# A change to a kernel

A Trainium2 kernel in raw Bass. Each change is traced through the code before it is run; then its result is given, and at the end why.

## The inputs

From the reference program:

~~~python
kernel_name = 'mk_vit_tower_d2_tok_img768_r4_74bfb1'
~~~

The reference program's inputs, by name, type and shape:

~~~text
x: float32 [64, 3, 224, 224]
L0_tok_W: float32 [192, 768]
L0_tok_b: float32 [192]
L0_tok_class_token: float32 [1, 192]
L0_tok_pos_embed: float32 [197, 192]
L0_attn_W: float32 [3, 192, 192]
L0_ffn_Wg: float32 [3, 192]
L0_ffn_W1: float32 [3, 192, 768]
L0_ffn_b1: float32 [3, 768]
L0_ffn_W2: float32 [3, 768, 192]
L0_ffn_b2: float32 [3, 192]
L1_attn_w_qkv: float32 [576, 192]
L1_attn_w_proj: float32 [192, 192]
L1_attn_b_proj: float32 [192]
L1_ffn_fc1_w: float32 [768, 192]
L1_ffn_fc1_b: float32 [768]
L1_ffn_fc2_w: float32 [192, 768]
L1_ffn_fc2_b: float32 [192]
L1_ffn_gate_pair: float32 [6, 2, 192]
L1_ffn_atom_in_w: float32 [5, 768, 192]
L1_ffn_atom_in_b: float32 [5, 768]
L1_ffn_atom_out_w: float32 [5, 192, 768]
L1_ffn_atom_out_b: float32 [5, 192]
L1_ffn_balance_bias: float32 [6, 2]
~~~

## The kernel

This version passes the check below. Parts that the changes do not touch are left out, as marked.

~~~python
from contextlib import ExitStack
# ... lines 2 to 7 stand in the diff
AX = mybir.AxisListType.X
IMAGES, CHANNELS, SIDE = 64, 3, 224
GRID = 14
PS = SIDE // GRID
D = 192
F = 768
SEQ = GRID * GRID + 1
R = 99
T = 2
SP_ = R * T
KC = 96
NK = D // KC
HC = F // 128
TOKK = CHANNELS * PS * PS // 128
HEADS, HD = 12, 16
GROUPS = HEADS // 4
EXPERTS = 3
NCLS, ATOMS = 6, 5
EPS = 1e-5
# ... lines 27 to 34 stand in the diff
    for k in range(n):
        order.append((STAGES[k], 0, 0))
# ... lines 37 to 43 stand in the diff
               balance, out, scratch):
    with ExitStack() as ctx:
        def sb(name, shape, dt=F32, stack=ctx):
            return stack.enter_context(nc.sbuf_tensor(name, shape, dt))
        def sem(name):
            return ctx.enter_context(nc.semaphore(name))
        def both(name):
            return [sem(f"{name}_{p}") for p in range(2)]
# ... lines 52 to 57 stand in the diff
        tok_wT = sb("tok_wT", [128, TOKK, D])
        qk_fold = sb("qk_fold", [KC, NK, D])
        attn_wv = sb("attn_wv", [KC, NK, D])
        wgT = sb("wgT", [KC, NK, EXPERTS])
        qk_wT = sb("qk_wT", [KC, NK, 2 * HEADS * 32])
# ... lines 63 to 65 left out
        fc1_wT = sb("fc1_wT", [KC, NK, HC, 128])
        fc1_bc = sb("fc1_bc", [128, HC])
        fc2_wT = sb("fc2_wT", [128, HC, D])
        fc2_brow = sb("fc2_brow", [1, D])
        atom_brow = sb("atom_brow", [1, ATOMS, D])
        atom_bc = sb("atom_bc", [128, ATOMS, HC])
        with ExitStack() as early:
# ... lines 73 to 75 left out
            qkv_n = sb("qkv_n", [KC, 6, D], stack=early)
            proj_n = sb("proj_n", [KC, NK, HEADS, 32], stack=early)
            fc1_n = sb("fc1_n", [128, HC, D], stack=early)
# ... lines 79 to 86 stand in the diff
            xin = sb("xin", [XROWS, PS, SIDE], stack=loop)
            xg = sb("xg", [XROWS, GRID, PS * PS], stack=loop)
            xT = sb("xT", [128, 2 * XROWS * GRID + 4], stack=loop)
# ... lines 90 to 94 left out
            xnT = two("xnT", [KC, NK, SP_])
            gT = two("gT", [KC, NK, SP_])
            vals = two("vals", [R, T, D + 16])
# ... lines 98 to 104 stand in the diff
            lexp = two("lexp", [R, EXPERTS])
            lsum = two("lsum", [R, 1])
            linv = two("linv", [R, 1])
            ltop = two("ltop", [R, 1])
            weight = two("weight", [R, 1])
            below = two("below", [R, 2])
            expert = two("expert", [1, 1], I32)
            w1_sb = two("w1_sb", [KC, NK, F])
# ... lines 113 to 127 stand in the diff
        gbias = sb("gbias", [IMAGES, 2 * NCLS])
        prod = sb("prod", [IMAGES, 2 * NCLS, D])
# ... lines 130 to 133 left out
        coef = sb("coef", [IMAGES, NCLS, 2])
        atom_inT = [sb(f"atom_inT{a}", [KC, NK, HC, 128]) for a in range(2)]
# ... lines 136 to 143 stand in the diff
        consts, zeros = sem("consts"), sem("zeros")
        w_turned, w_placed = sem("w_turned"), sem("w_placed")
        x_loaded, x_regrouped, x_turned = sem("x_loaded"), sem("x_regrouped"), sem("x_turned")
        x_placed_v, x_placed_a = sem("x_placed_v"), sem("x_placed_a")
        tok_done, h_ready = both("tok_done"), both("h_ready")
        stats_ready, moments_ready = both("stats_ready"), both("moments_ready")
        eps_added, rstd_ready = both("eps_added"), both("rstd_ready")
        xn_ready, xn_turned, xnT_ready = both("xn_ready"), both("xn_turned"), both("xnT_ready")
        g_done, g_ready, v_done, v_ready = both("g_done"), both("g_ready"), both("v_done"), both("v_ready")
        s0_done, nmax0_ready, p0_ready = both("s0_done"), both("nmax0_ready"), both("p0_ready")
        p0_turned, p0T_ready, inv0_ready, o0_done = (both("p0_turned"), both("p0T_ready"),
                                                     both("inv0_ready"), both("o0_done"))
        xsum_ready, logit_done, logit_ready = both("xsum_ready"), both("logit_done"), both("logit_ready")
        nlmax_ready, lexp_ready, below_ready = both("nlmax_ready"), both("lexp_ready"), both("below_ready")
# ... lines 158 to 167 stand in the diff
        c_turned, c_placed, a_hid, a_gelu = sem("c_turned"), sem("c_placed"), sem("a_hid"), sem("a_gelu")
        cand_done, cls_step, cls_pool, cls_exp = (sem("cand_done"), sem("cls_step"), sem("cls_pool"),
# ... lines 170 to 182 left out
        for w in range(2):
            for k in range(NK):
                turns.append(([attn_n[:, w, j, k * KC:(k + 1) * KC] for j in range(NK)], qkT[:, w, k, :], None))
        ATTN_TURNS = len(turns)
        turns.append(([wg_n[:, k * KC:(k + 1) * KC] for k in range(NK)],
# ... lines 188 to 194 stand in the diff
        for g in range(GROUPS):
            turns.append(([proj_n[:, k, 4 * g:4 * g + 4, :].rearrange("p h d -> p (h d)") for k in range(NK)],
# ... lines 197 to 203 left out
        def route(c, r):
# ... lines 205 to 223 left out
        def x_tile(u):
            hh, q = divmod(u, 3)
            lo, hi = PX[q]
            dst = xT[:, hh * XROWS * GRID:(hh + 1) * XROWS * GRID].rearrange("p (r x) -> p x r", x=GRID)
# ... lines 228 to 245 left out
        def _(sp):
# ... lines 247 to 252 left out
            sp.dma_start(pos_b[0:R - 1, 1, :], pos[R:SEQ, :]).then_inc(ld_tok, 16)
            sp.dma_start(pos_b[R - 1:R, 0, :], pos[0:1, :]).then_inc(ld_tok, 16)
            sp.dma_start(row_add[0:R - 1, 0, :], tok_b.unsqueeze(0).broadcast_to([R - 1, D])).then_inc(ld_tok, 16)
            sp.dma_start(row_add[0:R - 1, 1, :], tok_b.unsqueeze(0).broadcast_to([R - 1, D])).then_inc(ld_tok, 16)
# ... lines 257 to 259 left out
            for k in range(NK):
                sp.dma_start(proj_n[:, k, :, 0:HD],
                             w_proj[k * KC:(k + 1) * KC, :].rearrange("p (h d) -> p h d", d=HD)).then_inc(ld_late, 16)
            sp.dma_start(proj_brow[:], b_proj.unsqueeze(0)).then_inc(ld_late, 16)
            sp.dma_start(fc1_n[:], fc1_w.rearrange("(p c) d -> p c d", c=HC)).then_inc(ld_late, 16)
            sp.dma_start(fc1_bc[:], fc1_b.rearrange("(p c) -> p c", c=HC)).then_inc(ld_late, 16)
            sp.dma_start(fc2_n[:], fc2_w.rearrange("(k p) f -> p k f", k=NK)).then_inc(ld_late, 16)
            sp.dma_start(fc2_brow[:], fc2_b.unsqueeze(0)).then_inc(ld_late, 16)
# ... lines 268 to 274 stand in the diff
                if name == "x" and not (isinstance(it, int) and it == PAIRS - 1):
                    sp.wait_ge(x_regrouped, 3 * it + 3)
                    sp.dma_start(xin[:], x_rows[bass.ds((it + 1) * XROWS, XROWS)]).then_inc(x_loaded, 16)
                if name == "route":
# ... lines 279 to 281 left out
                    sp.dma_start(w1_sb[p][:], w1[bass.ds(e, 1)].rearrange("o (k p) f -> (o p) k f", k=NK)
                                 ).then_inc(experts_loaded[p], 16)
                    sp.dma_start(w2_sb[p][:], w2[bass.ds(e, 1)].rearrange("o (p c) d -> (o p) c d", c=HC)
                                 ).then_inc(experts_loaded[p], 16)
# ... lines 286 to 299 stand in the diff
                                 y[p][NCLS - 1:R - 1, 0, :]).then_inc(stored[p], 16)
                    sp.dma_start(out[bass.ds(img, 1), R:SEQ].rearrange("o s d -> (o s) d"),
                                 y[p][0:R - 1, 1, :]).then_inc(stored[p], 16)
            run_stages(sp, stages, peel_last=True)
            for p in range(2):
# ... lines 305 to 310 stand in the diff
            sp.dma_start(gbias[:], balance.rearrange("n r -> (n r)").unsqueeze(0)
                         .broadcast_to([IMAGES, 2 * NCLS])).then_inc(ld_cls, 16)
# ... lines 313 to 316 left out
        def _(pool):
            g = nc.gpsimd
            g.memset(ident[:], 0.0).then_inc(consts, 1)
# ... lines 320 to 325 left out
            g.tensor_scalar(not_cls[:], ident[0:R, R - 1:R], -1.0, 1.0, ALU.mult, ALU.add).then_inc(consts, 1)
            pool.wait_ge(consts, 4)
            def regroup(it):
# ... lines 329 to 332 left out
                for lo, hi in PX:
                    dst = xg[:, lo:hi, :].rearrange("p x (i j) -> p i x j", j=PS)
                    src = xin[:, :, lo * PS:hi * PS].rearrange("p i (x j) -> p i x j", j=PS)
# ... lines 336 to 355 stand in the diff
        @block.tensor
        def _(pe):
            t_ = nc.tensor
            def turn(ins, dst, sem_):
# ... lines 360 to 382 left out
            def patches(p, t):
                for k in range(TOKK):
                    c, hh = k // 2, k % 2
                    at = (hh * XROWS + (p * CHANNELS + c) * GRID) * GRID + t * (R - 1)
                    yield xT[:, at:at + R], tok_wT[:, k, :]
            def accumulate(dst, pairs):
                pairs = list(pairs)
                for j, (a, b) in enumerate(pairs):
                    last = t_.matmul(dst, a, b, start=(j == 0), stop=(j == len(pairs) - 1))
                return last
            def turn_tokens(p, it, n, b):
                pe.wait_ge(xn_ready[p], 4 * it + n)
                for k in range(NK):
                    for t in range(T):
                        last = t_.transpose(b[0:KC, k * SP_ + t * R:k * SP_ + (t + 1) * R],
                                            hx[p][:, 1, t, k * KC:(k + 1) * KC], ident[0:R, 0:R])
                last.then_inc(xn_turned[p], 1)
            def values(p, it, b, w):
                for t in range(T):
# ... lines 402 to 423 stand in the diff
                    for u in range(6):
                        hh, q = divmod(u, 3)
                        if u >= 3:
                            pe.wait_ge(x_placed_v if u % 2 else x_placed_a, 3 * it + (u - 3) // 2 + 1)
                        if hh == 0:
                            pe.wait_ge(x_regrouped, 3 * it + q + 1)
                        for j, px in enumerate(range(*PX[q])):
                            src = xg[:, px, hh * 128:(hh + 1) * 128]
# ... lines 432 to 445 stand in the diff
                        last = accumulate(b[2][0:KC, m * SP_:(m + 1) * SP_],
                                          [(qk_fold[:, k, m * KC:(m + 1) * KC], xnT[p][:, k, :]) for k in range(NK)])
# ... lines 448 to 462 left out
                elif name == "o0":
                    pe.wait_ge(p0T_ready[p], it + 1)
# ... lines 465 to 471 stand in the diff
                    pe.wait_ge(xsum_ready[p], it + 1)
# ... lines 473 to 484 stand in the diff
                            last = accumulate(b[1 + j][:, (m % 2) * SP_:(m % 2 + 1) * SP_],
# ... lines 486 to 527 stand in the diff
                        last = accumulate(b[0][0:R, t * D:(t + 1) * D],
# ... lines 529 to 539 stand in the diff
            pe.wait_ge(ld_atoms, 16 * (2 + 2 * ATOMS))
            pe.wait_ge(cls_ready, 1)
# ... lines 542 to 546 left out
            for a in range(ATOMS):
# ... lines 548 to 553 left out
                for c in range(HC):
# ... lines 555 to 557 left out
                    dst = all_banks[2 + u % 2][:, 0:w].rearrange("p (n b) -> p n b", b=IMAGES)
# ... lines 559 to 561 left out
            for c in range(NCLS):
                if c >= 2:
                    pe.wait_ge(combined, 2 * c - 2)
                for r in range(2):
                    src, col, dst = route(c, r)
# ... lines 567 to 571 left out
        def _(dve):
            v = nc.vector
            v.memset(pos_b[:], 0.0)
            v.memset(row_add[:], 0.0)
            v.memset(proj_n[:], 0.0).then_inc(zeros, 1)
# ... lines 577 to 584 stand in the diff
                dve.sem_inc(cls_stored[p], 32)
                dve.sem_inc(stored[p], 32)
# ... lines 587 to 598 stand in the diff
                    v.tensor_scalar(dst, src, f, None, ALU.mult).then_inc(w_placed, 1)
            for m in range(NK):
                dve.wait_ge(w_turned, len(turns) + m + 1)
                v.tensor_scalar(qk_fold[:, m, :], all_banks[m][0:KC, 0:D], D ** -0.5, None,
                                ALU.mult).then_inc(w_placed, 1)
            v.tensor_tensor(pos_b[:], pos_b[:], row_add[:], ALU.add).then_inc(w_placed, 1)
            dve.wait_ge(w_placed, len(turns) + NK + 1)
            def layer_norm(p, it, n):
                h, xn = hx[p][:, 0, :, :], hx[p][:, 1, :, :]
                dve.wait_ge(h_ready[p], 4 * it + n)
                for t in range(T):
                    last = v.bn_stats(stats[p][:, t, :], h[:, t, :])
                last.then_inc(stats_ready[p], 1)
                dve.wait_ge(stats_ready[p], 4 * it + n)
                dve.nop(nofuse=True)
                for t in range(T):
                    last = v.bn_aggr(moments[p][:, t, :], stats[p][:, t, :])
                last.then_inc(moments_ready[p], 1)
                dve.wait_ge(rstd_ready[p], 4 * it + n)
                for t in range(T):
# ... lines 619 to 627 stand in the diff
                if name == "x":
                    for u in range(0, 6, 2):
# ... lines 630 to 636 stand in the diff
                    dve.wait_ge(cls_stored[p], 32 * it + 32)
# ... lines 638 to 652 stand in the diff
                    dve.wait_ge(o0_done[p], it + 1)
# ... lines 654 to 659 left out
                elif name == "route":
                    dve.wait_ge(xnT_ready[p], 4 * it + 2)
                    v.tensor_reduce(xsum[p][:], xnT[p][:, :, 0:SEQ], AX, ALU.add).then_inc(xsum_ready[p], 1)
                    dve.wait_ge(logit_done[p], it + 1)
                    v.tensor_scalar(logit[p][:], b[1][0:R, 0:EXPERTS], 1.0 / SEQ, None, ALU.mult).then_inc(logit_ready[p], 1)
                    dve.wait_ge(logit_ready[p], it + 1)
                    v.tensor_reduce(nlmax[p][:], logit[p][:], AX, ALU.max, negate=True).then_inc(nlmax_ready[p], 1)
# ... lines 667 to 670 left out
                    v.scalar_tensor_tensor(out=expert[p][:], in0=below[p][0:1, 1:2], scalar=1.0,
                                           in1=below[p][0:1, 0:1], op0=ALU.add, op1=ALU.mult).then_inc(expert_ready[p], 1)
                    dve.wait_ge(lexp_ready[p], it + 1)
                    v.tensor_reduce(ltop[p][:], lexp[p][:], AX, ALU.max)
# ... lines 675 to 706 stand in the diff
                                    ALU.add).then_inc(out_ready[p], 1)
            run_stages(dve, stages)
            for p in range(2):
                dve.wait_ge(out_ready[p], PAIRS)
                dve.wait_ge(stored[p], 32 * PAIRS + 32)
                dve.wait_ge(cls_stored[p], 32 * PAIRS + 32)
            v.memset(half[:], 0.5).then_inc(cls_ready, 1)
            for n, (ins, dst) in enumerate(cls_turns + [job for jobs in atom_turns for job in jobs]):
                dve.wait_ge(c_turned, n + 1)
                a, job = divmod(n - len(cls_turns), len(atom_turns[0]))
                if a >= 2 and job == 0:
                    dve.wait_ge(a_hid, (a - 1) * HC)
                v.tensor_copy(dst, all_banks[n % 2][0:ins[0].shape[1], 0:width(ins)]).then_inc(c_placed, 1)
# ... lines 720 to 767 left out
        def _(act):
            s_ = nc.scalar
            def softmax_weights(dst, src, nmax, total):
                for t in range(T):
                    last = s_.activation(dst[:, t, 0:SEQ], src[0:R, t * SP_:t * SP_ + SEQ], ACT.Exp,
                                         bias=nmax[:, t:t + 1], scale=1.0, accum_out=total[:, t:t + 1])
                return last
            def stages(name, p, it):
                b = bank[p]
                if name == "x":
                    for u in range(1, 6, 2):
                        act.wait_ge(x_turned, 6 * it + u + 1)
                        dst, src = x_tile(u)
                        s_.activation(dst, src, ACT.Copy).then_inc(x_placed_a, 1)
                elif name == "q0":
                    act.wait_ge(g_done[p], it + 1)
                    s_.activation(gT[p][:].rearrange("p k s -> p (k s)"), b[2][0:KC, 0:NK * SP_],
                                  ACT.Copy).then_inc(g_ready[p], 1)
                    act.wait_ge(v_done[p], 2 * it + 1)
                    s_.activation(vals[p][:, :, 0:D], b[3][0:R, 0:T * D].rearrange("p (t d) -> p t d", t=T),
                                  ACT.Copy).then_inc(v_ready[p], 1)
                elif name == "s0":
                    act.wait_ge(nmax0_ready[p], it + 1)
                    softmax_weights(probs0[p], b[0], nmax0[p], sum0[p]).then_inc(p0_ready[p], 1)
                elif name == "route":
# ... lines 793 to 822 stand in the diff
                act.wait_ge(a_hid, u + 1)
                n = atom_hid[a].shape[2]
                s_.activation(atom_hid[a][:, c, :, :], all_banks[2 + u % 2][:, 0:n * IMAGES]
                              .rearrange("p (n b) -> p n b", b=IMAGES), ACT.Gelu,
                              bias=atom_bc[:, a, c:c + 1], scale=1.0).then_inc(a_gelu, 1)
            act.wait_ge(cls_step, SHIFT_STEP)
            s_.activation(small[:, 2, :], small[:, 1, :], ACT.Exp).then_inc(cls_exp, 1)
# ... lines 830 to 834 left out
def kernel(**inputs):
# ... lines 836 to 841 left out
    for name in _INS:
        a = _np.ascontiguousarray(inputs[name])
        arrays[f"in_{name}_dram"] = a
        args.append(nc.dram_tensor(f"in_{name}_dram", a.shape, _mybir.dt.from_np(a.dtype), kind="ExternalInput").ap())
# ... lines 846 to 850 left out
~~~

## The check

Each version is built for the chip and then run in the instruction-level simulator with its race detector on. The run must end, and the outputs must be finite and agree with the reference within bounds. A version can fail by a data race, a semaphore race, a deadlock, NaN or inf, wrong values, a read of memory that it has not written, or a refusal by the build. The simulator fills memory that was never written with NaN and refuses most reads of bytes that still belong to an earlier tile.

## Change 1, to the kernel above

~~~diff
--- before.py
+++ after.py
@@ -2,6 +2,7 @@
 import concourse.bass as bass
 from concourse import mybir
 F32 = mybir.dt.float32
+F32R = mybir.dt.float32r
 I32 = mybir.dt.int32
 ALU = mybir.AluOpType
 ACT = mybir.ActivationFunctionType
@@ -27,8 +28,12 @@
 PAIRS = IMAGES // 2
 XROWS = 2 * CHANNELS * GRID
 PX = [(0, 5), (5, 10), (10, 14)]
-STAGES = (["tok", "ln1", "q0", "s0", "p0", "o0", "ln2", "route", "hid0", "out0", "ln3", "qkv"]
-          + [("head", s) for s in range(HEADS + 3)] + ["proj", "ln4", "hid1", "out1"])
+RING = 6
+STAGES = (["tok0", "tok1", "norm1", "turn1", "q0", "s0", "idle", "p0", "o0", "norm2", "turn2", "route"]
+          + ["idle"] * 4 + ["hid0_0", "hid0_1", "hid0_2", "out0_0", "out0_1", "norm3", "turn3", "qk1", "v1"]
+          + [("max", j) for j in range(HEADS // 2)] + ["maxT"]
+          + [("att", s) for s in range(HEADS + 2)]
+          + ["proj", "norm4", "turn4", "hid1_0", "hid1_1", "hid1_2", "out1_0", "out1_1"])
 def merged_order(lag):
     n = len(STAGES)
     order = [("x", 0, 0)]
@@ -37,7 +42,8 @@
         j = (k - lag) % n
         order.append((STAGES[j], 1, 0 if k >= lag else 1))
     return order
-LAG = 15
+LAG = 22
+TURN_BANK = {1: 1, 2: 3, 3: 0, 4: 1}
 ORDER = merged_order(LAG)
 def vit_kernel(nc, x, tok_w, tok_b, cls_tok, pos, attn_w, wg, w1, b1, w2, b2, w_qkv, w_proj, b_proj,
                fc1_w, fc1_b, fc2_w, fc2_b, gate_pair, atom_in_w, atom_in_b, atom_out_w, atom_out_b,
@@ -52,6 +58,9 @@
         ident = sb("ident", [128, 128])
         ones = sb("ones", [1, 128])
         not_cls = sb("not_cls", [R, 1])
+        ones32 = sb("ones32", [R, 32])
+        rest_factor = sb("rest_factor", [128, 1])
+        select = sb("select", [HEADS, HEADS, R], F32R)
         minus_half = sb("minus_half", [128, T])
         eps = sb("eps", [128, T])
         pos_b = sb("pos_b", [R, T, D])
@@ -79,8 +88,8 @@
             fc2_n = sb("fc2_n", [KC, NK, F], stack=early)
             wg_n = sb("wg_n", [EXPERTS, D], stack=early)
             row_add = sb("row_add", [R, T, D], stack=early)
-        atom_in_n = [sb(f"atom_in_n{a}", [128, HC, D]) for a in range(ATOMS)]
-        atom_out_n = [sb(f"atom_out_n{a}", [KC, NK, F]) for a in range(ATOMS)]
+        atom_in_n = [sb(f"atom_in_n{a}", [128, HC, D]) for a in range(ATOMS - 1)]
+        atom_out_n = [sb(f"atom_out_n{a}", [KC, NK, F]) for a in range(ATOMS - 1)]
         with ExitStack() as loop:
             def two(name, shape, dt=F32):
                 return [sb(f"{name}{p}", shape, dt, loop) for p in range(2)]
@@ -98,7 +107,6 @@
             nmax0 = two("nmax0", [R, T])
             sum0 = two("sum0", [R, T])
             inv0 = two("inv0", [R, T])
-            turned = two("turned", [R, 2, T, SP_])
             xsum = two("xsum", [KC, NK])
             logit = two("logit", [R, EXPERTS])
             nlmax = two("nlmax", [R, 1])
@@ -113,15 +121,20 @@
             w2_sb = two("w2_sb", [128, HC, D])
             b1_sb = two("b1_sb", [128, HC])
             b2_sb = two("b2_sb", [1, D])
-            hidT = two("hidT", [128, HC, SP_])
-            qkh = two("qkh", [128, 2 * GROUPS, SP_])
-            nmax1 = two("nmax1", [R, HEADS, T])
-            sum1 = two("sum1", [R, HEADS, T])
-            inv1 = two("inv1", [R, HEADS, T])
-            probs1 = two("probs1", [R, 3, T, SP_])
-            probs0 = [probs1[p][:, 0, :, :] for p in range(2)]
+            with ExitStack() as hid:
+                hidT = [sb(f"hidT{p}", [128, HC, SP_], stack=hid) for p in range(2)]
+            hi = two("hi", [128, 2 * GROUPS, SP_], F32R)
+            rest = two("rest", [128, 2 * GROUPS, SP_], F32R)
+            nmax1 = two("nmax1", [R, T, HEADS])
+            nmaxT = two("nmaxT", [HEADS, SP_], F32R)
+            probs = two("probs", [R, RING, T, SP_])
+            inv1 = two("inv1", [128, SP_])
+            probs0 = [probs[p][:, 0, :, :] for p in range(2)]
+            turned = [probs[p][:, 1, :, :] for p in range(2)]
             headT = two("headT", [128, GROUPS, SP_])
             y = two("y", [R, T, D])
+        atom_in_n.append(sb(f"atom_in_n{ATOMS - 1}", [128, HC, D]))
+        atom_out_n.append(sb(f"atom_out_n{ATOMS - 1}", [KC, NK, F]))
         cls = sb("cls", [IMAGES, NCLS, 2, D])
         clsT = sb("clsT", [KC, NK, NCLS, IMAGES])
         gate = sb("gate", [IMAGES, 2 * NCLS, D])
@@ -136,8 +149,8 @@
         atom_outT = [sb(f"atom_outT{a}", [128, HC, D]) for a in range(ATOMS)]
         atom_hid = [sb(f"atom_hid{a}", [128, HC, 2 if a < 3 else 3, IMAGES]) for a in range(ATOMS)]
         half = sb("half", [IMAGES, 3 * NCLS])
-        bank = [[ctx.enter_context(nc.psum_tensor(f"bank{p}{k}", [128, 512], F32)) for k in range(4)]
-                for p in range(2)]
+        banks = [ctx.enter_context(nc.psum_tensor(f"banks{p}", [128, 4, 512], F32)) for p in range(2)]
+        bank = [[banks[p][:, k, :] for k in range(4)] for p in range(2)]
         all_banks = bank[0] + bank[1]
         ld_tok, ld_attn, ld_late, ld_cls = sem("ld_tok"), sem("ld_attn"), sem("ld_late"), sem("ld_cls")
         ld_atoms = sem("ld_atoms")
@@ -158,10 +171,10 @@
         expert_ready, experts_loaded = both("expert_ready"), both("experts_loaded")
         lparts_ready, weight_ready = both("lparts_ready"), both("weight_ready")
         hid_done, hid_ready, y_done = both("hid_done"), both("hid_ready"), both("y_done")
-        qk_done, qk_ready = both("qk_done"), both("qk_ready")
-        s1_done, nmax1_ready, p1_ready = both("s1_done"), both("nmax1_ready"), both("p1_ready")
-        inv1_ready, p1_normed = both("inv1_ready"), both("p1_normed")
-        p1_turned, p1T_ready = both("p1_turned"), both("p1T_ready")
+        qk_done, hi_ready, rest_ready = both("qk_done"), both("hi_ready"), both("rest_ready")
+        s1_done, nmax1_ready = both("s1_done"), both("nmax1_ready")
+        nmax_turned, nmaxT_ready = both("nmax_turned"), both("nmaxT_ready")
+        st_done, p1_ready, inv1_ready = both("st_done"), both("p1_ready"), both("inv1_ready")
         heads_done, heads_ready, proj_done = both("heads_done"), both("heads_ready"), both("proj_done")
         out_ready = both("out_ready")
         cls_stored, stored = both("cls_stored"), both("stored")
@@ -188,7 +201,7 @@
                       wgT[:, :, :].rearrange("p k e -> p (k e)"), None))
         for e in range(4):
             for k in range(NK):
-                dst = qk_wT[:, k, e * 6 * 32:(e + 1) * 6 * 32].rearrange("p (h d) -> p h d", d=32)[:, :, 0:HD]
+                dst = qk_wT[:, k, e * 6 * 32:(e + 1) * 6 * 32].rearrange("p (h r d) -> p h r d", d=HD, r=2)
                 turns.append(([qkv_n[:, e, k * KC:(k + 1) * KC]], dst, HD ** -0.5 if e < 2 else None))
         for k in range(NK):
             turns.append(([qkv_n[:, e, k * KC:(k + 1) * KC] for e in (4, 5)], v_wT[:, k, :], None))
@@ -268,7 +281,7 @@
             sp.dma_start(atom_brow[:], atom_out_b.unsqueeze(0)).then_inc(ld_atoms, 16)
             sp.dma_start(atom_bc[:], atom_in_b.rearrange("a (p c) -> p a c", c=HC)).then_inc(ld_atoms, 16)
             sp.wait_ge(w_placed, len(turns) + NK + 1)
-            for a in range(ATOMS):
+            for a in range(ATOMS - 1):
                 sp.dma_start(atom_in_n[a][:], atom_in_w[a].rearrange("(p c) d -> p c d", c=HC)).then_inc(ld_atoms, 16)
                 sp.dma_start(atom_out_n[a][:], atom_out_w[a].rearrange("(k p) f -> p k f", k=NK)).then_inc(ld_atoms, 16)
             def stages(name, p, it):
@@ -286,14 +299,14 @@
                     sp.dma_start(b1_sb[p][:], b1[bass.ds(e, 1)].rearrange("o (p c) -> (o p) c", c=HC)
                                  ).then_inc(experts_loaded[p], 16)
                     sp.dma_start(b2_sb[p][:], b2[bass.ds(e, 1)]).then_inc(experts_loaded[p], 16)
-                if name == "ln4":
+                if name == "norm4":
                     sp.wait_ge(xn_ready[p], 4 * it + 4)
                     img = 2 * it + p
                     sp.dma_start(scratch[bass.ds(img, 1), 1:NCLS].rearrange("o n k d -> (o n) k d"),
                                  hx[p][0:NCLS - 1, :, 0, :]).then_inc(cls_stored[p], 16)
                     sp.dma_start(scratch[bass.ds(img, 1), 0:1].rearrange("o n k d -> (o n) k d"),
                                  hx[p][R - 1:R, :, 0, :]).then_inc(cls_stored[p], 16)
-                if name == "out1":
+                if name == "out1_1":
                     sp.wait_ge(out_ready[p], it + 1)
                     img = 2 * it + p
                     sp.dma_start(out[bass.ds(img, 1), NCLS:R].rearrange("o s d -> (o s) d"),
@@ -305,6 +318,9 @@
                 sp.wait_ge(cls_stored[p], 32 * PAIRS + 32)
                 sp.wait_ge(stored[p], 32 * PAIRS + 32)
             sp.wait_ge(cls_ready, 1)
+            a = ATOMS - 1
+            sp.dma_start(atom_in_n[a][:], atom_in_w[a].rearrange("(p c) d -> p c d", c=HC)).then_inc(ld_atoms, 16)
+            sp.dma_start(atom_out_n[a][:], atom_out_w[a].rearrange("(k p) f -> p k f", k=NK)).then_inc(ld_atoms, 16)
             sp.dma_start(cls[:], scratch).then_inc(ld_cls, 16)
             sp.dma_start(gate[:], gate_pair.rearrange("n r d -> (n r) d").unsqueeze(0)
                          .broadcast_to([IMAGES, 2 * NCLS, D])).then_inc(ld_cls, 16)
@@ -336,20 +352,14 @@
                     g.tensor_copy(dst, src).then_inc(x_regrouped, 1)
             regroup(0)
             def stages(name, p, it):
-                if name == "tok" and p == 1 and not (isinstance(it, int) and it == PAIRS - 1):
+                if name == "tok0" and p == 1 and not (isinstance(it, int) and it == PAIRS - 1):
                     regroup(it + 1)
-                if name in ("ln1", "ln2", "ln3", "ln4"):
-                    n = 4 * it + int(name[2])
+                if name[:4] == "norm":
+                    n = 4 * it + int(name[4])
                     pool.wait_ge(moments_ready[p], n)
                     g.tensor_tensor(var_eps[p][:], moments[p][:, :, 1], eps[0:R, 0:T], ALU.add).then_inc(eps_added[p], 1)
                     pool.wait_ge(eps_added[p], n)
                     g.tensor_tensor(rstd[p][:], var_eps[p][:], minus_half[0:R, 0:T], ALU.pow).then_inc(rstd_ready[p], 1)
-                if name[0] == "head" and 1 <= name[1] <= HEADS:
-                    s = name[1] - 1
-                    pool.wait_ge(inv1_ready[p], HEADS * it + s + 1)
-                    w = probs1[p][:, s % 3, :, :]
-                    g.tensor_tensor(w, w, inv1[p][:, s, :].unsqueeze(2).broadcast_to([R, T, SP_]),
-                                    ALU.mult).then_inc(p1_normed[p], 1)
             run_stages(pool, stages, peel_last=True)
             pool.wait_ge(cls_step, 4)
             g.tensor_tensor(norms[:], sumsq[:], half[:], ALU.pow).then_inc(cls_pool, 1)
@@ -402,22 +412,21 @@
                     last = accumulate(b[0:R, t * D:(t + 1) * D],
                                       [(xnT[p][:, k, t * R:(t + 1) * R], w[:, k, :]) for k in range(NK)])
                 last.then_inc(v_done[p], 1)
-            def hidden(p, w):
-                for j in range(HC // 2):
-                    for c in (2 * j, 2 * j + 1):
-                        last = accumulate(bank[p][j][:, (c % 2) * SP_:(c % 2 + 1) * SP_],
-                                          [(w(k, c), xnT[p][:, k, :]) for k in range(NK)])
-                    last.then_inc(hid_done[p], 1)
-            def hid_out(p, it, n, w, brow):
+            def hidden(p, j, w):
+                for c in (2 * j, 2 * j + 1):
+                    last = accumulate(bank[p][j][:, (c % 2) * SP_:(c % 2 + 1) * SP_],
+                                      [(w(k, c), xnT[p][:, k, :]) for k in range(NK)])
+                last.then_inc(hid_done[p], 1)
+            def hid_out(p, it, n, t, w, brow):
                 b = bank[p][3]
-                for t in range(T):
-                    for c in range(HC):
-                        if t == 0 and c % 2 == 0:
-                            pe.wait_ge(hid_ready[p], 6 * it + 3 * n + c // 2 + 1)
-                        t_.matmul(b[0:R, t * D:(t + 1) * D], hidT[p][:, c, t * R:(t + 1) * R], w[:, c, :],
-                                  start=(c == 0), stop=False)
-                    last = t_.matmul(b[0:R, t * D:(t + 1) * D], ones[0:1, 0:R], brow[0:1, :], start=False, stop=True)
-                last.then_inc(y_done[p], 1)
+                for c in range(HC):
+                    if t == 0 and c % 2 == 0:
+                        pe.wait_ge(hid_ready[p], 6 * it + 3 * n + c // 2 + 1)
+                    t_.matmul(b[0:R, t * D:(t + 1) * D], hidT[p][:, c, t * R:(t + 1) * R], w[:, c, :],
+                              start=(c == 0), stop=False)
+                last = t_.matmul(b[0:R, t * D:(t + 1) * D], ones[0:1, 0:R], brow[0:1, :], start=False, stop=True)
+                if t == T - 1:
+                    last.then_inc(y_done[p], 1)
             def stages(name, p, it):
                 b = bank[p]
                 if name == "x":
@@ -432,14 +441,17 @@
                             last = t_.transpose(bank[0][u % 3][:, j * XROWS:(j + 1) * XROWS], src,
                                                 ident[0:XROWS, 0:XROWS])
                         last.then_inc(x_turned, 1)
-                elif name == "tok":
-                    pe.wait_ge(x_placed_v, 3 * it + 3)
-                    pe.wait_ge(x_placed_a, 3 * it + 3)
-                    for t in range(T):
-                        last = accumulate(b[0][0:R, t * D:(t + 1) * D], patches(p, t))
-                    last.then_inc(tok_done[p], 1)
-                elif name in ("ln1", "ln2", "ln3", "ln4"):
-                    turn_tokens(p, it, int(name[2]), b[{"ln1": 1, "ln2": 3, "ln3": 0, "ln4": 1}[name]])
+                elif name in ("tok0", "tok1"):
+                    if name == "tok0":
+                        pe.wait_ge(x_placed_v, 3 * it + 3)
+                        pe.wait_ge(x_placed_a, 3 * it + 3)
+                    t = int(name[3])
+                    last = accumulate(b[0][0:R, t * D:(t + 1) * D], patches(p, t))
+                    if t == T - 1:
+                        last.then_inc(tok_done[p], 1)
+                elif name[:4] == "turn":
+                    n = int(name[4])
+                    turn_tokens(p, it, n, b[TURN_BANK[n]])
                 elif name == "q0":
                     pe.wait_ge(xnT_ready[p], 4 * it + 1)
                     for m in range(NK):
@@ -465,7 +477,7 @@
                     pe.wait_ge(v_ready[p], 2 * it + 1)
                     for t in range(T):
                         last = accumulate(b[2][0:R, t * D:(t + 1) * D],
-                                          [(turned[p][:, 0, kt, t * R:(t + 1) * R], vals[p][:, kt, 0:D])
+                                          [(turned[p][:, kt, t * R:(t + 1) * R], vals[p][:, kt, 0:D])
                                            for kt in range(T)])
                     last.then_inc(o0_done[p], 1)
                 elif name == "route":
@@ -473,12 +485,13 @@
                     accumulate(b[1][0:R, 0:EXPERTS],
                                [(xsum[p][:, k:k + 1].broadcast_to([KC, R]), wgT[:, k, :]) for k in range(NK)]
                                ).then_inc(logit_done[p], 1)
-                elif name == "hid0":
-                    pe.wait_ge(experts_loaded[p], 64 * it + 64)
-                    hidden(p, lambda k, c: w1_sb[p][:, k, c::HC])
-                elif name == "out0":
-                    hid_out(p, it, 0, w2_sb[p], b2_sb[p])
-                elif name == "qkv":
+                elif name[:4] == "hid0":
+                    if name == "hid0_0":
+                        pe.wait_ge(experts_loaded[p], 64 * it + 64)
+                    hidden(p, int(name[5]), lambda k, c: w1_sb[p][:, k, c::HC])
+                elif name[:4] == "out0":
+                    hid_out(p, it, 0, int(name[5]), w2_sb[p], b2_sb[p])
+                elif name == "qk1":
                     pe.wait_ge(xnT_ready[p], 4 * it + 3)
                     for j in range(GROUPS):
                         for m in (2 * j, 2 * j + 1):
@@ -486,42 +499,56 @@
                                               [(qk_wT[:, k, m * 128:(m + 1) * 128], xnT[p][:, k, :])
                                                for k in range(NK)])
                         last.then_inc(qk_done[p], 1)
+                elif name == "v1":
                     values(p, it, b[0], v_wT)
-                elif name[0] == "head":
+                elif name[0] == "max":
+                    j = name[1]
+                    if j == 0:
+                        pe.wait_ge(hi_ready[p], GROUPS * it + GROUPS)
+                        pe.wait_ge(rest_ready[p], GROUPS * it + GROUPS)
+                        pe.wait_ge(v_ready[p], 2 * it + 2)
+                    if j >= 2:
+                        pe.wait_ge(nmax1_ready[p], 6 * it + j - 1)
+                    for h in (2 * j, 2 * j + 1):
+                        r, gr = (h % 4) * 32, h // 4
+                        for t in range(T):
+                            last = t_.matmul(b[h % 4][0:R, t * SP_:(t + 1) * SP_],
+                                             rest[p][r:r + 32, gr, t * R:(t + 1) * R],
+                                             hi[p][r:r + 32, GROUPS + gr, :], start=True, stop=True)
+                    last.then_inc(s1_done[p], 1)
+                elif name == "maxT":
+                    pe.wait_ge(nmax1_ready[p], 6 * it + 6)
+                    for t in range(T):
+                        last = t_.transpose(b[0][0:HEADS, t * R:(t + 1) * R], nmax1[p][:, t, :], ident[0:R, 0:R])
+                    last.then_inc(nmax_turned[p], 1)
+                elif name[0] == "att":
                     s = name[1]
                     if s < HEADS:
                         if s == 0:
-                            pe.wait_ge(qk_ready[p], 3 * it + 3)
-                            pe.wait_ge(v_ready[p], 2 * it + 2)
+                            pe.wait_ge(nmaxT_ready[p], it + 1)
                         if s >= 2:
                             pe.wait_ge(p1_ready[p], HEADS * it + s - 1)
                         r, gr = (s % 4) * 32, s // 4
-                        for t in range(T):
-                            last = t_.matmul(b[s % 2][0:R, t * SP_:(t + 1) * SP_],
-                                             qkh[p][r:r + HD, gr, t * R:(t + 1) * R],
-                                             qkh[p][r:r + HD, GROUPS + gr, :], start=True, stop=True)
-                        last.then_inc(s1_done[p], 1)
-                    if 2 <= s < HEADS + 2:
-                        h = s - 2
-                        pe.wait_ge(p1_normed[p], HEADS * it + h + 1)
-                        if h:
-                            pe.wait_ge(p1T_ready[p], HEADS * it + h)
                         for kt in range(T):
-                            for t in range(T):
-                                last = t_.transpose(b[2][0:R, kt * SP_ + t * R:kt * SP_ + (t + 1) * R],
-                                                    probs1[p][:, h % 3, t, kt * R:(kt + 1) * R], ident[0:R, 0:R])
-                        last.then_inc(p1_turned[p], 1)
-                    if s >= 3:
-                        h = s - 3
-                        pe.wait_ge(p1T_ready[p], HEADS * it + h + 1)
-                        if h % 4 == 0 and h:
-                            pe.wait_ge(heads_ready[p], GROUPS * it + h // 4)
-                        r = (h % 4) * 32
+                            last = accumulate(b[s % 2][0:R, kt * SP_:(kt + 1) * SP_],
+                                              [(w[p][r:r + 32, GROUPS + gr, kt * R:(kt + 1) * R],
+                                                rest[p][r:r + 32, gr, :]) for w in (hi, rest)]
+                                              + [(select[:, s, :], nmaxT[p][:, :])])
+                        last.then_inc(st_done[p], 1)
+                    if s % 4 == 1 and s > 4:
+                        gr = s // 4 - 1
+                        pe.wait_ge(p1_ready[p], HEADS * it + 4 * gr + 4)
+                        if gr:
+                            pe.wait_ge(heads_ready[p], GROUPS * it + gr)
                         for kt in range(T):
-                            last = t_.matmul(b[3][r:r + 32, 0:SP_], vals[p][:, kt, h * HD:h * HD + 32],
-                                             turned[p][:, h % 2, kt, :], start=(kt == 0), stop=(kt == T - 1))
-                        if h % 4 == 3:
-                            last.then_inc(heads_done[p], 1)
+                            rows = R if kt == 0 else R - 1
+                            for dst in (b[2], b[3]):
+                                for h in range(4 * gr, 4 * gr + 4):
+                                    r = (h % 4) * 32
+                                    w = vals[p][0:rows, kt, h * HD:h * HD + 32] if dst is b[2] else ones32[0:rows, :]
+                                    last = t_.matmul(dst[r:r + 32, 0:SP_], w, probs[p][0:rows, h % RING, kt, :],
+                                                     start=(kt == 0), stop=(kt == T - 1))
+                        last.then_inc(heads_done[p], 1)
                 elif name == "proj":
                     pe.wait_ge(heads_ready[p], GROUPS * it + GROUPS)
                     for t in range(T):
@@ -529,11 +556,11 @@
                                           [(headT[p][:, gr, t * R:(t + 1) * R], proj_wT[:, gr, :])
                                            for gr in range(GROUPS)] + [(ones[0:1, 0:R], proj_brow[0:1, :])])
                     last.then_inc(proj_done[p], 1)
-                elif name == "hid1":
+                elif name[:4] == "hid1":
                     pe.wait_ge(xnT_ready[p], 4 * it + 4)
-                    hidden(p, lambda k, c: fc1_wT[:, k, c, :])
-                elif name == "out1":
-                    hid_out(p, it, 1, fc2_wT, fc2_brow)
+                    hidden(p, int(name[5]), lambda k, c: fc1_wT[:, k, c, :])
+                elif name[:4] == "out1":
+                    hid_out(p, it, 1, int(name[5]), fc2_wT, fc2_brow)
             run_stages(pe, stages)
             n = 0
             pe.wait_ge(ld_cls, 48)
@@ -577,8 +604,9 @@
             v.memset(qk_wT[:], 0.0)
             v.memset(xT[:, 2 * XROWS * GRID:], 0.0)
             v.memset(ones[:], 1.0)
+            v.memset(ones32[:], 1.0)
             for p in range(2):
-                v.memset(probs1[p][:, :, :, SEQ:SP_], 0.0)
+                v.memset(probs[p][:, 0, :, SEQ:SP_], 0.0)
                 last = v.memset(vals[p][:, :, D:D + 16], 0.0)
             last.then_inc(zeros, 1)
             for p in range(2):
@@ -587,12 +615,15 @@
             dve.wait_ge(zeros, 2)
             dve.wait_ge(ld_tok, 16 * 7)
             dve.wait_ge(consts, 4)
+            v.tensor_copy(select[:], ident[0:HEADS, 0:HEADS].unsqueeze(2).broadcast_to([HEADS, HEADS, R]))
+            v.tensor_reduce(rest_factor[:], ident[:].rearrange("p (h r d) -> p h r d", d=HD, r=2)[:, :, 1, :],
+                            mybir.AxisListType.XY, ALU.add, negate=True)
             for j, (ins, dst, f) in enumerate(turns):
                 dve.wait_ge(w_turned, j + 1)
                 m, n = ins[0].shape[1], width(ins)
                 src = all_banks[j % 8][0:m, 0:n]
-                if len(dst.shape) == 3:
-                    src = src.rearrange("p (h d) -> p h d", d=HD)
+                if len(dst.shape) == 4:
+                    src = src.rearrange("p (h d) -> p h d", d=HD).unsqueeze(2).broadcast_to([m, n // HD, 2, HD])
                 if f is None:
                     v.tensor_copy(dst, src).then_inc(w_placed, 1)
                 else:
@@ -619,9 +650,6 @@
                     last = v.tensor_scalar(xn[:, t, :], h[:, t, :], moments[p][:, t, 0:1], rstd[p][:, t:t + 1],
                                            ALU.subtract, ALU.mult)
                 last.then_inc(xn_ready[p], 1)
-                b = bank[p][{1: 1, 2: 3, 3: 0, 4: 1}[n]]
-                dve.wait_ge(xn_turned[p], 4 * it + n)
-                v.tensor_copy(xnT[p][:].rearrange("p k s -> p (k s)"), b[0:KC, 0:NK * SP_]).then_inc(xnT_ready[p], 1)
             def stages(name, p, it):
                 b = bank[p]
                 h = hx[p][:, 0, :, :].rearrange("p t d -> p (t d)")
@@ -630,7 +658,7 @@
                         dve.wait_ge(x_turned, 6 * it + u + 1)
                         dst, src = x_tile(u)
                         v.tensor_copy(dst, src).then_inc(x_placed_v, 1)
-                elif name == "tok":
+                elif name == "tok1":
                     dve.wait_ge(tok_done[p], it + 1)
                     if not (isinstance(it, int) and it == 0):
                         dve.wait_ge(out_ready[p], it)
@@ -638,15 +666,20 @@
                     v.scalar_tensor_tensor(out=h, in0=b[0][0:R, 0:T * D], scalar=not_cls[:, 0:1],
                                            in1=pos_b[:].rearrange("p t d -> p (t d)"),
                                            op0=ALU.mult, op1=ALU.add).then_inc(h_ready[p], 1)
-                elif name in ("ln1", "ln2", "ln3", "ln4"):
-                    layer_norm(p, it, int(name[2]))
+                elif name[:4] == "norm":
+                    layer_norm(p, it, int(name[4]))
+                elif name[:4] == "turn":
+                    n = int(name[4])
+                    dve.wait_ge(xn_turned[p], 4 * it + n)
+                    v.tensor_copy(xnT[p][:].rearrange("p k s -> p (k s)"),
+                                  b[TURN_BANK[n]][0:KC, 0:NK * SP_]).then_inc(xnT_ready[p], 1)
                 elif name == "s0":
                     dve.wait_ge(s0_done[p], it + 1)
                     v.tensor_reduce(nmax0[p][:], b[0][0:R, 0:T * SP_].rearrange("p (t s) -> p t s", s=SP_)[:, :, 0:SEQ],
                                     AX, ALU.max, negate=True).then_inc(nmax0_ready[p], 1)
                 elif name == "p0":
                     dve.wait_ge(p0_turned[p], it + 1)
-                    v.tensor_copy(turned[p][:, 0, :, :].rearrange("p k s -> p (k s)"),
+                    v.tensor_copy(turned[p].rearrange("p k s -> p (k s)"),
                                   b[1][0:R, 0:T * SP_]).then_inc(p0T_ready[p], 1)
                     v.reciprocal(inv0[p][:], sum0[p][:]).then_inc(inv0_ready[p], 1)
                 elif name == "o0":
@@ -675,32 +708,43 @@
                     v.reciprocal(linv[p][:], lsum[p][:]).then_inc(lparts_ready[p], 1)
                     dve.wait_ge(lparts_ready[p], it + 1)
                     v.tensor_tensor(weight[p][:], ltop[p][:], linv[p][:], ALU.mult).then_inc(weight_ready[p], 1)
-                elif name == "out0":
+                elif name == "out0_1":
                     dve.wait_ge(y_done[p], 2 * it + 1)
                     dve.wait_ge(weight_ready[p], it + 1)
                     v.scalar_tensor_tensor(out=h, in0=b[3][0:R, 0:T * D], scalar=weight[p][:, 0:1], in1=h,
                                            op0=ALU.mult, op1=ALU.add).then_inc(h_ready[p], 1)
-                elif name[0] == "head":
-                    s = name[1]
-                    if s < HEADS:
-                        dve.wait_ge(s1_done[p], HEADS * it + s + 1)
-                        src = b[s % 2][0:R, 0:T * SP_].rearrange("p (t s) -> p t s", s=SP_)[:, :, 0:SEQ]
-                        v.tensor_reduce(nmax1[p][:, s, :], src, AX, ALU.max, negate=True).then_inc(nmax1_ready[p], 1)
-                    if 1 <= s <= HEADS:
-                        dve.wait_ge(p1_ready[p], HEADS * it + s)
-                        v.reciprocal(inv1[p][:, s - 1, :], sum1[p][:, s - 1, :]).then_inc(inv1_ready[p], 1)
-                    if 2 <= s < HEADS + 2:
-                        dve.wait_ge(p1_turned[p], HEADS * it + s - 1)
-                        v.tensor_copy(turned[p][:, s % 2, :, :].rearrange("p k s -> p (k s)"),
-                                      b[2][0:R, 0:T * SP_]).then_inc(p1T_ready[p], 1)
-                    if s >= 3 and (s - 3) % 4 == 3:
-                        gr = (s - 3) // 4
-                        dve.wait_ge(heads_done[p], GROUPS * it + gr + 1)
-                        v.tensor_copy(headT[p][:, gr, :], b[3][:, 0:SP_]).then_inc(heads_ready[p], 1)
+                elif name == "qk1":
+                    for j in range(GROUPS):
+                        dve.wait_ge(hi_ready[p], GROUPS * it + j + 1)
+                        m = 2 * j
+                        for lo, end, f in {0: [(0, 2, rest_factor[:, 0:1])],
+                                           1: [(2, 3, rest_factor[:, 0:1]), (3, 4, -1.0)],
+                                           2: [(4, 6, -1.0)]}[j]:
+                            last = v.scalar_tensor_tensor(
+                                out=rest[p][:, lo:end, :].rearrange("p m s -> p (m s)"),
+                                in0=hi[p][:, lo:end, :].bitcast(F32).rearrange("p m s -> p (m s)"), scalar=f,
+                                in1=b[1 + j][:, (lo - m) * SP_:(end - m) * SP_], op0=ALU.mult, op1=ALU.add)
+                        last.then_inc(rest_ready[p], 1)
+                elif name[0] == "max":
+                    j = name[1]
+                    dve.wait_ge(s1_done[p], 6 * it + j + 1)
+                    k = 2 * (j % 2)
+                    src = banks[p][0:R, k:k + 2, 0:T * SP_].rearrange("p h (t s) -> p h t s", s=SP_)[:, :, :, 0:SEQ]
+                    v.tensor_reduce(nmax1[p][:, :, 2 * j:2 * j + 2].rearrange("p t h -> p h t"), src, AX, ALU.max,
+                                    negate=True).then_inc(nmax1_ready[p], 1)
+                elif name == "maxT":
+                    dve.wait_ge(nmax_turned[p], it + 1)
+                    v.tensor_copy(nmaxT[p][:], b[0][0:HEADS, 0:SP_]).then_inc(nmaxT_ready[p], 1)
+                elif name[0] == "att" and name[1] % 4 == 1 and name[1] > 4:
+                    gr = name[1] // 4 - 1
+                    dve.wait_ge(heads_done[p], GROUPS * it + gr + 1)
+                    v.reciprocal(inv1[p][:], b[3][:, 0:SP_]).then_inc(inv1_ready[p], 1)
+                    dve.wait_ge(inv1_ready[p], GROUPS * it + gr + 1)
+                    v.tensor_tensor(headT[p][:, gr, :], b[2][:, 0:SP_], inv1[p][:], ALU.mult).then_inc(heads_ready[p], 1)
                 elif name == "proj":
                     dve.wait_ge(proj_done[p], it + 1)
                     v.tensor_tensor(h, b[0][0:R, 0:T * D], h, ALU.add).then_inc(h_ready[p], 1)
-                elif name == "out1":
+                elif name == "out1_1":
                     dve.wait_ge(y_done[p], 2 * it + 2)
                     dve.wait_ge(stored[p], 32 * it + 32)
                     v.tensor_tensor(y[p][:].rearrange("p t d -> p (t d)"), b[3][0:R, 0:T * D], h,
@@ -793,30 +837,30 @@
                     act.wait_ge(nlmax_ready[p], it + 1)
                     s_.activation(lexp[p][:], logit[p][:], ACT.Exp, bias=nlmax[p][:, 0:1], scale=1.0,
                                   accum_out=lsum[p][:]).then_inc(lexp_ready[p], 1)
-                elif name in ("hid0", "hid1"):
-                    n = 6 * it + (3 if name == "hid1" else 0)
-                    bias = fc1_bc if name == "hid1" else b1_sb[p]
-                    for j in range(HC // 2):
-                        act.wait_ge(hid_done[p], n + j + 1)
-                        for c in (2 * j, 2 * j + 1):
-                            last = s_.activation(hidT[p][:, c, :], b[j][:, (c % 2) * SP_:(c % 2 + 1) * SP_], ACT.Gelu,
-                                                 bias=bias[:, c:c + 1], scale=1.0)
-                        last.then_inc(hid_ready[p], 1)
-                elif name == "qkv":
+                elif name[:3] == "hid":
+                    layer, j = int(name[3]), int(name[5])
+                    bias = fc1_bc if layer else b1_sb[p]
+                    act.wait_ge(hid_done[p], 6 * it + 3 * layer + j + 1)
+                    for c in (2 * j, 2 * j + 1):
+                        last = s_.activation(hidT[p][:, c, :], b[j][:, (c % 2) * SP_:(c % 2 + 1) * SP_], ACT.Gelu,
+                                             bias=bias[:, c:c + 1], scale=1.0)
+                    last.then_inc(hid_ready[p], 1)
+                elif name == "qk1":
                     for j in range(GROUPS):
                         act.wait_ge(qk_done[p], GROUPS * it + j + 1)
-                        s_.activation(qkh[p][:, 2 * j:2 * j + 2, :].rearrange("p m s -> p (m s)"),
-                                      b[1 + j][:, 0:2 * SP_], ACT.Copy).then_inc(qk_ready[p], 1)
+                        s_.activation(hi[p][:, 2 * j:2 * j + 2, :].rearrange("p m s -> p (m s)"),
+                                      b[1 + j][:, 0:2 * SP_], ACT.Copy).then_inc(hi_ready[p], 1)
+                elif name == "v1":
                     act.wait_ge(v_done[p], 2 * it + 2)
                     s_.activation(vals[p][:, :, 0:D], b[0][0:R, 0:T * D].rearrange("p (t d) -> p t d", t=T),
                                   ACT.Copy).then_inc(v_ready[p], 1)
-                elif name[0] == "head" and name[1] < HEADS:
+                elif name[0] == "att" and name[1] < HEADS:
                     s = name[1]
-                    if s >= 3:
-                        act.wait_ge(p1_turned[p], HEADS * it + s - 2)
-                    act.wait_ge(nmax1_ready[p], HEADS * it + s + 1)
-                    softmax_weights(probs1[p][:, s % 3], b[s % 2], nmax1[p][:, s, :], sum1[p][:, s, :]
-                                    ).then_inc(p1_ready[p], 1)
+                    if s >= RING:
+                        act.wait_ge(heads_done[p], GROUPS * it + (s - RING) // 4 + 1)
+                    act.wait_ge(st_done[p], HEADS * it + s + 1)
+                    s_.activation(probs[p][:, s % RING, :, :].rearrange("p k s -> p (k s)"), b[s % 2][0:R, 0:T * SP_],
+                                  ACT.Exp).then_inc(p1_ready[p], 1)
             run_stages(act, stages)
             for u in range(ATOMS * HC):
                 a, c = divmod(u, HC)
~~~

### Trace

1. Hunks in order.
- F32R alias. RING = 6, finer STAGES, LAG 22, TURN_BANK.
- New `ones32`, `rest_factor`, `select` (F32R).
- Last atom's staging is allocated after the loop stack and loaded late.
- `turned` becomes `probs` slot 1, `probs0` slot 0. `hidT` gets a short stack, then `hi`, `rest`, `nmax1`, `nmaxT`, `probs`, `inv1`.
- PSUM becomes `banks[p]` [128, 4, 512], viewed as four banks.
- Semaphores `hi_ready`, `rest_ready`, `nmax_turned`, `nmaxT_ready`, `st_done` added; `p1_normed`, `p1_turned`, `p1T_ready`, `qk_ready` removed.
- `qk_wT` gets duplicated 16-row halves.
- SP and Pool stage names change; Pool normalisation removed.
- PE: split tok, hid and out; new `max`, `maxT`, `att`.
- DVE and ACT counterparts.

2. Stage list: 12 + 4 + 9 + 6 + 1 + 14 + 8 = 54 entries. Every engine walks the same ORDER. Tuple names sliced with `[:4]` never equal a string; `name[0] == "att"` matches only tuples. `hid0_2` gives layer 0, j 2. No stage is taken twice.

3. Does `hi` damage `hidT`? Both are [128, 6, 198] of 4 bytes, 4752 B, in order p = 0, 1, so `hi[p]` lies on `hidT[p]`. ACT writes `hi` after `act.wait_ge(qk_done[p], ...)`; PE issued that after its out0 matmuls, and the Trainium skill's TensorE page says matmuls complete in program order. The next `hidT` write waits for `hid_done`, behind all PE reads of `hi`; DVE's reads are covered by PE's `rest_ready` wait. Closed.

4. Space. Growth: `select` 4752, `probs` 9504, `nmaxT` 1584, new `inv1` 1584, `ones32` and `rest_factor` 132. Savings: `turned` 6336, the old small statistics a few hundred, and one atom's staging, 4608 + 6144 = 10752. `hi` plus `rest` replace `hidT` plus `qkh`. The net is about a hundred bytes; the total cannot be formed with lines left out.

5. Split arithmetic. `qk_wT` slices have 192 columns = 6 x 2 x 16; src is [96, 6, 2, 16] broadcast, so shapes agree. `rest_factor` sums identity columns with r = 1 and negates: 0 on first halves, -1 on second. For q (m 0 to 2), `rest` = [q; q - hi]. For k (m 3 to 5), factor -1 gives [k - hi; k - hi]. The j = 1 split (2,3), (3,4) sits at offsets 0 and 198 of b[2]. Then `hi`·`rest` + `rest`·`rest` is the whole product. Values are sound.

6. F32R operands: both sides of each such matmul are F32R, and each is written under that dtype by ACT or DVE (`hi`, `rest`, `select`, `nmaxT`). DVE reads `hi` through `.bitcast(F32)`. `select` and `rest_factor` are written after `dve.wait_ge(consts, 4)` and before the `w_placed` chain. The Trainium skill does not say more about F32R operand legality.

7. `max` stages. Heads 0,1 use b[0], b[1]; 2,3 use b[2], b[3]; 4,5 use b[0], b[1] after `nmax1_ready >= 6 it + 1`. j = 5 waits for 4, which is j = 3's reduce, on the same banks. The first stage waits for `hi_ready`, `rest_ready` and `v_ready`, freeing all four banks. DVE reads [R, 2, 2, 197] into [R, 2, 2]. `maxT` waits for 6, then places 12 rows by 198 in b[0]. Closed.

8. Ring. ACT s = 6 overwrites head 0 after `heads_done >= 1`; s = 9 overwrites head 3, also 1; s = 10 overwrites head 4 and asks (4 // 4) + 1 = 2; s = 11 asks 2. PE gives the first at s = 5 (needs `p1_ready` 4), the second at s = 9 (needs 8), the third at s = 13 (needs 12). Each wait is met by an earlier or the same stage of the other engine, so no cycle. DVE `heads_ready` from s = 5 frees b[2], b[3] before s = 9.

9. Stale column. Slot 0's column 197 is zeroed once, yet `att` writes all 396 columns, and `softmax_weights` writes only 0:SEQ. Does the next image's layer 0 use it? After the transpose it is row 98 of kt = 1, multiplied by `vals[98, 1]`. That token has h = 0: `not_cls` is 0 at row R-1, and `pos_b` and `row_add` stay 0 there, so its normed row and its value are 0. The stale exponential is finite at ordinary scores. The product is 0; closed. In `att`, `rows = R - 1` for kt = 1 drops the padding key.

10. Head sums. In b[2] and b[3] four groups are open together, at partitions 0, 32, 64, 96. The skill's PSUM page says first-matmul clearing is per bank and quadrant, so they do not clear each other. `vals` at h = 11 ends at 208 = D + 16. `inv1` is rewritten only after a `heads_done` that follows `heads_ready`.

11. Late atom load: SP waits for `cls_ready`, which DVE raises after all outputs and stores. PE still waits for 16 * (2 + 2 * ATOMS), the same total. Closed.

12. Row tiles in `att`. Question: are the three matmuls of one accumulation on one row tile? The first two read `[r:r + 32]` with r = (s % 4) * 32; the third reads `select[:, s, :]` and `nmaxT[p][:, :]`, 12 partitions from 0. At s = 0 all are row tile 0. At s = 1 the first two are on row tile 32, the third on row tile 0, all writing b[1][0:99, 0:198]; then kt = 1 returns to row tile 32 in the same bank. At s = 11: tile 96, then 0, in b[1]. `accumulate` puts no wait between them. Both kinds have K at most 32 and M = 99, so one tiling mode.

13. Does queue order suffice? The skill's PSUM page states that different row tiles may not access one bank at the same time, that software must order them, and that two such TensorE writes into one bank and quadrant raise PSUM_COLLISION, or give wrong sums at tiny widths. In-order starting and finishing does not keep the write streams apart, since tiles of different row groups overlap in the array. In the old head stage, matmuls of different row tiles in one bank (s and s + 2) had a `p1_ready` wait between them; the bias matmul with K = 1 follows a full-height matmul, whose rows overlap it. The new third operand is the first ungated mix of disjoint row tiles in one bank. It occurs for s % 4 = 1, 2, 3 on every image. Whether the race detector models it is not printed.

14. Weighing. Semaphores, ring, overlays, padding and arithmetic close. What stands is the ungated switch from row tile 32, 64 or 96 to row tile 0 inside one accumulation in b[s % 2], a PSUM bank conflict first met at att stage 1. It follows from the printed lines; only its detection is uncertain. The forecast is a bank conflict, reported as a race, with a substantial chance that the checker lets TensorE's own order stand and the version passes.

Verdict before the run: it fails with a data race (chance of passing: 49 in 100).

### Result

The version failed with a data race.

~~~text
PsumBankConflict: PSUM bank conflict (core 0): PE WRITE(banks0) and the earlier PE WRITE(banks0) both use PSUM bank 1, partitions 0-31, and nothing orders them: the earlier instruction is PE instruction #258 and engine PE is only synchronized with PE instructions through #246. PSUM collision: two Tensor Engine matmuls from different row tiles (stationary operands at SBUF partitions 32 and 0, tiling mode 32x128) write the same PSUM bank quadrant (partitions 0-98 and 0-98) without ordering. The PE array runs different row tiles of one tiling mode concurrently; on trn2 this is NRT error 1004 (PSUM_COLLISION) at 4 or more fp32 columns per matmul and silently wrong sums at 1-2 columns.
Prior Instruction I-852 :  PE Matmult out=[dt.float32@banks0_set+512:[[2048, 99], [1, 198]]] in=[dt.float32r@rest0_set+38016:[[1188, 32], [1, 198]], dt.float32r@rest0_set+38610:[[1188, 32], [1, 99]]] start_tensor_calc=False stop_tensor_calc=False tile_size=(32, 128) tile_position=(32, 0) 
Current Instruction I-853 :  PE Matmult out=[dt.float32@banks0_set+512:[[2048, 99], [1, 198]]] in=[dt.float32r@nmaxT0_set:[[198, 12], [1, 198]], dt.float32r@select_set+99:[[1188, 12], [1, 99]]] start_tensor_calc=False stop_tensor_calc=True tile_size=(32, 128) tile_position=(0, 0) 
~~~

## Trying a fix

Steps 12 and 13 found it: the earlier write, I-852, is `rest` on row tile 32; the current one, I-853, is `select`/`nmaxT` on tile 0, both in bank 1. The repair makes the third operand full-height, with zeros below row `HEADS`, leaving one row tile per mode.

~~~diff
--- before.py
+++ after.py
@@ -61,5 +61,5 @@
         ones32 = sb("ones32", [R, 32])
         rest_factor = sb("rest_factor", [128, 1])
-        select = sb("select", [HEADS, HEADS, R], F32R)
+        select = sb("select", [128, HEADS, R], F32R)
         minus_half = sb("minus_half", [128, T])
         eps = sb("eps", [128, T])
@@ -127,5 +127,5 @@
             rest = two("rest", [128, 2 * GROUPS, SP_], F32R)
             nmax1 = two("nmax1", [R, T, HEADS])
-            nmaxT = two("nmaxT", [HEADS, SP_], F32R)
+            nmaxT = two("nmaxT", [128, SP_], F32R)
             probs = two("probs", [R, RING, T, SP_])
             inv1 = two("inv1", [128, SP_])
@@ -616,5 +616,7 @@
             dve.wait_ge(ld_tok, 16 * 7)
             dve.wait_ge(consts, 4)
-            v.tensor_copy(select[:], ident[0:HEADS, 0:HEADS].unsqueeze(2).broadcast_to([HEADS, HEADS, R]))
+            v.tensor_copy(select[:], ident[:, 0:HEADS].unsqueeze(2).broadcast_to([128, HEADS, R]))
+            for p in range(2):
+                v.tensor_copy(nmaxT[p][:], ident[:, 0:1].broadcast_to([128, SP_]))
             v.tensor_reduce(rest_factor[:], ident[:].rearrange("p (h r d) -> p h r d", d=HD, r=2)[:, :, 1, :],
                             mybir.AxisListType.XY, ALU.add, negate=True)
@@ -735,5 +737,5 @@
                 elif name == "maxT":
                     dve.wait_ge(nmax_turned[p], it + 1)
-                    v.tensor_copy(nmaxT[p][:], b[0][0:HEADS, 0:SP_]).then_inc(nmaxT_ready[p], 1)
+                    v.tensor_copy(nmaxT[p][0:HEADS, :], b[0][0:HEADS, 0:SP_]).then_inc(nmaxT_ready[p], 1)
                 elif name[0] == "att" and name[1] % 4 == 1 and name[1] > 4:
                     gr = name[1] // 4 - 1
~~~

The third matmul now uses all 128 rows, so it overlaps every smaller row tile, as `proj` already mixes K = 128 with K = 1. Rows from 12 on are zero on both sides; `maxT` overwrites row 0's initial 1. Bytes per partition do not grow. The remaining risks are a detector that also refuses mixed heights here, a preamble overlay of `nmaxT` in left-out lines, and a fault hidden later in the head stages. Passing is the likelier end. Chance of passing: 77 in 100.

The patched version passed the check.

The pass confirms that, with full-height `select` and `nmaxT`, the detector accepts the three-matmul accumulation, and that the later stages hold in the simulator; the patched version was not run on a chip. It cures the fault without added waits. It gives up the third operand's 12-row contraction: that matmul now takes the whole array height. The initial fill of `nmaxT` was not tested alone, and the printed lines show no second place to mend.

## Why change 1 failed

The deciding rule stands in the Trainium skill's PSUM page: two matmuls from different row tiles of one tiling mode may not write one bank and quadrant unordered, and queue order is not enough. Before the change, the score matmuls of each old head stage kept to one row tile, and the `p1_ready` wait stood between stages whose scores shared a bank. A chip would be harmed: the page measured error 1004 at 4 or more columns, and here there are 198.

The trace in hindsight. The forecast was right. Step 12 decided it and step 13 supplied the rule and the contrast with the `p1_ready` gate of the old head stage.

Step 5 leaves one thing unsaid: taken exactly, its terms sum to k·(2q − hi). The plain product needs the first half of `rest` rounded to `hi` as F32R, which the step does not state. Step 4 could form no total, and step 9 leans partly on left-out lines for the padding row. The failing run settles step 13's doubt: the detector does model row tiles. That run stopped at the first such pair; the patched version then ran to the end, so the ring, the overlays and the values held in the simulator.

To carry over. When a matmul with a short contraction joins an accumulation group, or writes a bank that another short matmul writes, compare the start partitions of the operands of both: disjoint row tiles of one tiling mode writing the same bank and quadrant need a wait or an explicit drain between them, or the operand can be moved to the same row tile or widened, with zeros, to the full height.
